# A change to a kernel

A Trainium2 kernel in raw Bass. Each change is traced through the code before it is run; then its result is given, and at the end why.

## The inputs

From the reference program:

~~~python
kernel_name = 'mk_macaron_d1_jaxref_r8_2928b3'
~~~

The reference program's inputs, by name, type and shape:

~~~text
L0_attn_hidden_states: float32 [8, 256, 128]
L0_attn_Wq: float32 [128, 128]
L0_attn_Wk: float32 [128, 128]
L0_attn_Wv: float32 [128, 128]
L0_attn_conv_q: float32 [128, 4]
L0_attn_conv_k: float32 [128, 4]
L0_attn_conv_v: float32 [128, 4]
L0_attn_Wb: float32 [128, 4]
L0_attn_fir_s: float32 [128, 3]
L0_attn_fir_m: float32 [128, 15]
L0_attn_fir_l: float32 [128, 64]
L0_attn_gW1: float32 [2688, 256]
L0_attn_gb1: float32 [256]
L0_attn_gW2: float32 [256, 20]
L0_attn_gb2: float32 [20]
L0_attn_log_tau: float32 [4]
L0_attn_eps_logit: float32 [4, 5]
L0_attn_norm_w: float32 [32]
L0_attn_Wo: float32 [128, 128]
L0_ffn_w1_w: float32 [512, 128]
L0_ffn_w1_s: float32 [512]
L0_ffn_w2_w: float32 [512, 128]
L0_ffn_w2_s: float32 [512]
L0_ffn_h1_w: float32 [512, 512]
L0_ffn_h1_s: float32 [512]
L0_ffn_h2_w: float32 [512, 512]
L0_ffn_h2_s: float32 [512]
L0_ffn_w3_w: float32 [128, 512]
L0_ffn_w3_s: float32 [128]
~~~

## The kernel

This version passes the check below. Parts that the changes do not touch are left out, as marked.

~~~python
from contextlib import ExitStack
import concourse.bass as bass
from concourse import mybir
ALU = mybir.AluOpType
ACT = mybir.ActivationFunctionType
AX_X = mybir.AxisListType.X
F32 = mybir.dt.float32
F32R = mybir.dt.float32r
B, L, D, H, P = 8, 256, 128, 4, 5
DH = D // H
HID = 512
KT = HID // 128
TILE = 512
NT = B * L // TILE
NCH = L // DH
TAPS = 4
PAD = 4
HIST, WIN = 64, 96
LN_EPS, L2_EPS, RMS_EPS = 1e-5, 1e-6, 1e-5
MIX_SPLIT = 24
NRING = 4
def ffn_steps(f):
    last = f == 1
    s = [] if last else [("in", f, 0), ("in", f, 1), ("scan", f, 0)]
    s += [("mean", f, 0), ("mean", f, 1)]
    s += [] if last else [("scan", f, 1)]
    s += [("var", f, 0), ("var", f, 1)]
    s += [] if last else [("flag", f, 0)]
    for a in range(0, NT, 2):
        b = a + 1
        more = a + 2 < NT
        if more and not last:
            s += [("up", f, a), ("flag", f, 1), ("up", f, b)]
        else:
            s += [("up", f, a), ("up", f, b)]
        if more and last:
            s += [("hid1", f, a), ("scale", 2, 1), ("hid1", f, b), ("wo", 2, 2), ("wo", 2, 3), ("hid2", f, a),
                  ("mean", f, 2), ("mean", f, 3), ("var", f, 2), ("var", f, 3), ("hid2", f, b)]
        elif more:
            s += [("hid1", f, a), ("in", f, a + 2), ("in", f, b + 2), ("mean", f, a + 2), ("mean", f, b + 2),
                  ("scan", f, 2), ("hid1", f, b), ("var", f, a + 2), ("var", f, b + 2), ("flag", f, 2), ("hid2", f, a), ("hid2", f, b)]
        elif last:
            s += [("hid1", f, a), ("hid1", f, b), ("hid2", f, a), ("hid2", f, b)]
        else:
            s += [("hid1", f, a), ("mean", 2, 0), ("mean", 2, 1), ("gsum", f, 1), ("hid1", f, b),
                  ("var", 2, 0), ("var", 2, 1), ("hid2", f, a), ("hid2", f, b)]
        s += [("down", f, a), ("down", f, b)]
        s += [("gsum", f, 0)] if more and not last else []
        s += [("out", f, a), ("out", f, b)] if last else []
    return s
def att_steps():
    s = []
    for t in range(NT):
        s.append(("qkv", 2, t))
        if t + 2 < NT:
            s += [("mean", 2, t + 2), ("var", 2, t + 2)]
        if t:
            s.append(("sumsq", 2, t - 1))
    s += [("sumsq", 2, NT - 1), ("gram", 2, 0), ("inverse", 2, 0)]
    s += [("window", 2, i) for i in range(16)]
    s += [("gram", 2, 1), ("inverse", 2, 1)]
    s += [("token", 2, i) for i in range(12)]
    s += [("fir", 2, i) for i in range(16)]
    s += [("chain", 2, n) for n in range(NCH)]
    s += [("stats", 2, 0)]
    for half in range(2):
        s += [("gate", 2, 2 * half + i) for i in range(2)] + [("logit", 2, 2 * half + i) for i in range(2)]
        s += [("soft", 2, 0), ("mix", 2, 0)] if half == 0 else []
    s += [("scale", 2, 0), ("soft", 2, 1), ("wo", 2, 0), ("wo", 2, 1)]
    return s
STEPS = ffn_steps(0) + att_steps() + ffn_steps(1)
RING_A = {"in": 1, "gsum": 1, "up": KT, "hid1": KT, "hid2": KT, "out": 1, "qkv": 4, "window": 1, "token": 1, "fir": 1,
          "gate": 2}
RING_D = {"mean": 1, "flag": 1, "var": 1, "up": KT, "down": 1, "sumsq": 2, "gram": H, "logit": 1, "wo": 1}
def ring_of(step):
    kind, _, i = step
    return RING_A.get(kind, 0), RING_D.get(kind, 0)
def before(kinds, weight=lambda s: 1):
    out, n = {}, 0
    for s in STEPS:
        out[s] = n
        if s[0] in kinds:
            n += weight(s)
    return out, n
ANY = {s[0] for s in STEPS}
A_AT, _ = before(ANY, lambda s: ring_of(s)[0])
D_AT, _ = before(ANY, lambda s: ring_of(s)[1])
LAYERS = ("up", "hid1", "hid2")
SET_AT, _ = before(LAYERS)
USED_AT, _ = before(("hid1", "hid2", "down"))
USERS = [s for s in STEPS if s[0] in ("hid1", "hid2", "down")]
NORM_AT, _ = before(("mean",))
VAR_AT, _ = before(("var",))
UP_AT, _ = before(("up",))
STAT_ORDER = (0, 1, 2, 4, 3)
V = dict(s1=0, s2=4, g1=8, g2=12, s3=16, norm=17, ltau=18, gb2=19, gb1=20, epsl=22,
         atau=28, etau=29, eeps=30, lntau=35, s3h=36, itau=37, eps=38, rest=43, l2eps=44, lneps=45, rmseps=46,
         mtau=47, rt0=55, epsd=48)
NVEC = 27
ARENA = 38912
AO = dict(tinv=0, lmat=2048, tmp=4096, vt=5632, ny=34304, kq=13824, ktok=17920, vtok=19968,
# ... lines 102 to 104 left out
def program(nc, d, out):
    ctx = ExitStack()
    with ctx:
        def sb(name, shape, dt=F32, c=ctx):
            return c.enter_context(nc.sbuf_tensor(name, shape, dt))
        def sem(name):
            return ctx.enter_context(nc.semaphore(name))
        ps_a = [ctx.enter_context(nc.psum_tensor(f"ps_a{i}", [128, 512], F32)) for i in range(NRING)]
        ps_d = ctx.enter_context(nc.psum_tensor("ps_d", [128, NRING, 512], F32))
        x_t = sb("x_t", [128, B * L])
        ident = sb("ident", [128, 128])
        mean_w = sb("mean_w", [128, 128])
# ... lines 117 to 123 left out
        low_max = sb("low_max", [128, 3])
        low_any = sb("low_any", [128, 3], mybir.dt.int32)
# ... lines 126 to 132 left out
        w_f = [sb("w_f0", [128, 5632], F32R, c1)]
# ... lines 134 to 136 left out
        w_in = [sb("w_in0", [128, 5632], F32, c1), wst_1]
# ... lines 138 to 162 left out
        def at(name, *shape):
            n = 1
            for s in shape:
                n *= s
            v = arena[:, AO[name]:AO[name] + n]
            if len(shape) == 1:
                return v
            names = "abcdef"[:len(shape)]
            return v.rearrange(f"p ({' '.join(names)}) -> p {' '.join(names)}", **dict(zip(names, shape)))
        def ln_bufs(f):
            v = {0: ln_0, 1: ln_1, 2: at("ln", 8, TILE)}[f]
            return {k: v[:, 2 * i:2 * i + 2, :] for i, k in enumerate(("xc", "sq", "y", "u"))}
# ... lines 175 to 211 left out
        S = {n: sem(n) for n in names}
# ... lines 213 to 226 left out
        ms, var, rt, t2 = (sm[:, 704 + 32 * k:736 + 32 * k] for k in range(4))
        ny = at("ny", 4, TILE)
        pall = at("paths", P, 64, DH)
        def low_halves(lo, hi):
            return w_in[0][:, lo:hi].bitcast(mybir.dt.int16).rearrange("p (n x) -> p n x", x=2)[:, :, 0]
        def vc(name, i=0, n=1):
            return vec[:, V[name] + i:V[name] + i + n]
        def tile(ap, t):
            return ap[:, t * TILE:(t + 1) * TILE]
        def quarter(ap, i):
            return ap.rearrange("p (x t) -> p x t", t=64)[:, :, 16 * i:16 * i + 16]
        def x_tile(f, i):
            return quarter(x_t[:, :], i) if f == 1 else tile(x_t, i)
        def like_x(f, ap):
            return ap.rearrange("p (x t) -> p x t", t=16) if f == 1 else ap
        def chunked(ap, t):
            g, o = t // 2, 64 * (t % 2)
            return ap[:, NCH * g:NCH * g + NCH, o:o + 64].rearrange("p n (b t) -> p b n t", b=2)
        def plain(ap):
            return ap.rearrange("p (b n t) -> p b n t", b=2, n=NCH)
        def x_ready(e, f, t):
            if f == 0:
                e.wait_ge(S["act_a"], A_AT[("in", 0, t)] + 1)
            elif f == 2:
                e.wait_ge(S["dve_d"], D_AT[("down", 0, t)] + 1)
            else:
                e.wait_ge(S["dve_d"], D_AT[("wo", 2, t)] + 1)
        def part_entry(e, f):
            if f == 2:
                e.wait_ge(S["dve_d"], D_AT[("down", 0, NT - 1)] + 1)
                e.wait_ge(S["act_a"], A_AT[("gsum", 0, 1)] + 1)
                e.wait_ge(S["conv_round"], 1)
        def set_free(e, j):
            if j >= 3:
                user = USERS[j - 3]
                if user[0] == "down":
                    e.wait_ge(S["pe_d"], D_AT[user] + 1)
                else:
                    e.wait_ge(S["pe_a"], A_AT[user] + KT)
        ENTRY = {("qkv", 2, 0): 2}
        def load_weights(e, stage, first, second, rest):
            e.dma_start(stage[:, 0:512], d["w1"]).then_inc(first, 16)
            e.dma_start(stage[:, 512:1024], d["w2"]).then_inc(first, 16)
            for k, o in (("h1", 1024), ("h2", 3072)):
                e.dma_start(stage[:, o:o + 2048].rearrange("p (k n) -> p k n", k=KT),
                            d[k].rearrange("(k p) n -> p k n", p=128)).then_inc(second if k == "h1" else rest, 16)
            e.dma_start(stage[:, 5120:5632].rearrange("p (k n) -> p k n", k=KT),
                        d["w3"].rearrange("(k p) n -> p k n", p=128)).then_inc(rest, 16)
        def load_toep(e, grp):
            for h in range(H):
                rows = bass.AP(d["fir"].tensor, d["fir"].offset + (4 * h + grp) * 384 * 8, [[24, WIN], [8, WIN], [1, 8]])
                e.dma_start(toep[0:WIN, grp % 2, h], rows).then_inc(S[f"ld_t{grp % 2}"], 16)
        def mixture(e, first, end, own, settle):
            r = slice(first, end)
            w = pr64[:, r].rearrange("p t c -> p c t").unsqueeze(3).to_broadcast([128, P, end - first, DH])
            own(e.tensor_tensor(pall[:, :, r], pall[:, :, r], w, ALU.mult))
            settle()
            own(e.tensor_tensor(pall[:, 0:2, r], pall[:, 0:2, r], pall[:, 2:4, r], ALU.add))
            settle()
            own(e.tensor_tensor(paths[0][:, r], paths[0][:, r], paths[1][:, r], ALU.add))
            settle()
            return e.tensor_tensor(paths[0][:, r], paths[0][:, r], paths[4][:, r], ALU.add)
        blk = ctx.enter_context(nc.Block())
        @blk.sync
        def _(e):
# ... lines 292 to 301 left out
            for pair in range(2):
                if pair:
                    e.wait_ge(S["pe_a"], A_AT[("gsum", 0, 0)] + 1)
                for h2 in range(2):
                    r = D + 128 * (2 * pair + h2)
# ... lines 307 to 313 left out
            for grp in (2, 3):
                e.wait_ge(S["pe_a"], A_AT[("fir", 2, 4 * (grp - 2) + 3)] + 1)
                load_toep(e, grp)
            e.wait_ge(S["pe_a"], A_AT[("fir", 2, 15)] + 1)
            load_weights(e, w_in[1], S["ld_w2"], S["ld_h2"], S["ld_h2"])
            for t in range(NT):
                e.wait_ge(S["act_a"], A_AT[("out", 1, t)] + 1)
                for j in range(4):
                    e.dma_start(out_dram[8 * j:8 * j + 8, 16 * t:16 * t + 16, :], store[t][:, j]
# ... lines 323 to 325 left out
        def _(e):
            step = [0]
            def own(ins):
                step[0] += 1
                ins.then_inc(S["pool_step"], 1)
                e.wait_ge(S["pool_step"], step[0])
            own(e.memset(vc("lneps"), LN_EPS))
            e.memset(vc("rt0"), 0.0).then_inc(S["eps_set"], 1)
            own(e.memset(ident[:, :], 0.0))
            own(e.memset(mean_w[:, :], 1.0 / D))
            own(e.memset(vc("l2eps"), L2_EPS))
            own(e.memset(vc("rmseps"), RMS_EPS))
            own(e.affine_select(out=ident[:, :], in_=ident[:, :], compare_op=ALU.not_equal, fill=1.0,
                                base=0, pattern=[[-1, 128]], channel_multiplier=1))
            e.tensor_tensor(cent_w[:, :], ident[:, :], mean_w[:, :], ALU.subtract).then_inc(S["consts"], 1)
            own(e.memset(head_w[:, :], 0.0))
            own(e.memset(pick[:, :], 0.0))
# ... lines 343 to 350 left out
            own(e.tensor_copy(pick[:, 16:20], head_w[:, 0:128:32]))
            e.tensor_scalar(pick[:, 16:19], pick[:, 16:19], 1.0 / DH, None, ALU.mult).then_inc(S["mask_done"], 1)
            e.wait_ge(S["pe_a"], A_AT[("up", 0, NT - 1)] + KT)
            e.wait_ge(S["pe_d"], D_AT[("up", 0, NT - 1)] + KT)
            own(e.memset(xnp[:, 0, :, 0:PAD].bitcast(F32), 0.0))
            e.memset(xnp[:, 1, :, 0:PAD].bitcast(F32), 0.0).then_inc(S["xn_pad"], 1)
# ... lines 357 to 360 left out
            for g in range(2):
                own(e.memset(tinv[:, g], 0.0))
                e.memset(at("tinv", 2, DH * DH)[:, g, 0:DH * DH:DH + 1], 1.0).then_inc(S["eye_done"], 1)
            e.wait_ge(S["pe_a"], A_AT[("fir", 2, 15)] + 1)
            for parity in range(2):
                e.memset(block[:, parity], 0.0).then_inc(S["block_zero"], 1)
# ... lines 367 to 372 left out
        def _(e):
            step = [0]
            def own(ins):
                step[0] += 1
                ins.then_inc(S["act_step"], 1)
            def settle():
                e.wait_ge(S["act_step"], step[0])
# ... lines 380 to 382 left out
            def numbers():
                e.wait_ge(S["ld_vec"], 16)
                own(e.activation(vc("atau"), vc("ltau"), ACT.Abs))
                settle()
                own(e.activation(vc("etau"), vc("atau"), ACT.Exp, scale=-1.0))
                own(e.activation(vc("eeps", 0, P), vc("epsl", 0, P), ACT.Exp, scale=-1.0))
                settle()
                e.activation(vc("lntau"), vc("etau"), ACT.Ln, bias=1.0).then_inc(S["vec_act"], 1)
            def blocks(n):
                if n >= 2:
                    e.wait_ge(S["pe_o"], 2 * (n - 1))
                for q in range(4):
                    r = slice(32 * q, 32 * q + 32)
                    e.activation(block[r, n % 2, :, :, r], alt[r, :, :, n].rearrange("p g h a t -> p (g h) a t"),
                                 ACT.Copy).then_inc(S["act_block"], 1)
            def plain_u(n, g):
                e.wait_ge(S["dve_u"], 2 * n + g + 1)
                if n:
                    e.wait_ge(S["pe_o"], 2 * (n - 1) + g + 1)
                e.activation(u_sb[:, g], ps_a[g][:, 0:128], ACT.Copy).then_inc(S["act_u"], 1)
            def output(n, g):
                e.wait_ge(S["pe_o"], 2 * n + g + 1)
                dst = o_t[:, :].rearrange("p (b t) -> p b t", b=B)[:, 4 * g:4 * g + 4, DH * n:DH * n + DH]
                e.activation(dst, ps_a[2 + g][:, 0:128].rearrange("p (b t) -> p b t", b=4), ACT.Copy
                             ).then_inc(S["act_o"], 1)
            def squares(q):
                if q >= 2:
                    e.wait_ge(S["dve_stat"], q - 1)
                p, half = STAT_ORDER[q // 2], q % 2
                if p == 4:
                    e.wait_ge(S["path4"], 1)
                e.activation(sq_p[:, half], paths[p][:, 32 * half:32 * half + 32], ACT.Square
                             ).then_inc(S["act_stat"], 1)
            for s in STEPS:
                kind, f, i = s
                a, dd = A_AT[s], D_AT[s]
                bank = ps_a[a % NRING]
                if s in ENTRY:
                    part_entry(e, ENTRY[s])
                if kind == "in":
                    e.wait_ge(S["pe_a"], a + 1)
                    e.activation(tile(x_t, i), bank[:, :], ACT.Copy).then_inc(S["act_a"], 1)
                    if s == ("in", 0, 1):
                        e.wait_ge(S["ld_up"], 32)
                        e.activation(w_f[0][:, 0:1024], w_in[0][:, 0:1024], ACT.Copy).then_inc(S["up_round"], 1)
                elif kind == "gsum":
                    r = slice(64 * i, 64 * i + 64)
                    e.wait_ge(S["pe_a"], a + 1)
                    e.activation(gate_s[r, :], bank[r, 0:2 * D], ACT.Copy).then_inc(S["act_a"], 1)
                elif kind == "mean":
                    n = NORM_AT[s]
                    if n >= 2:
                        e.wait_ge(S["dve_xn"], n - 1)
                    e.wait_ge(S["pe_d"], dd + 1)
                    e.activation(lnb[f]["sq"][:, i % 2], ps_d[:, dd % NRING], ACT.Square).then_inc(S["act_sq"], 1)
                elif kind == "var":
                    e.wait_ge(S["pe_d"], dd + 1)
                    own(e.activation(lnb[f]["y"][:, i % 2], ps_d[:, dd % NRING], ACT.Abs_reciprocal_sqrt,
                                     bias=vc("lneps")))
                    settle()
                    e.activation(lnb[f]["sq"][:, i % 2], lnb[f]["y"][:, i % 2], ACT.Square, scale=0.5 ** 0.5).then_inc(S["act_t"], 1)
                    if s == ("var", 0, 1):
                        e.wait_ge(S["ld_h1"], 16)
                        e.activation(w_f[0][:, 1024:3072], w_in[0][:, 1024:3072], ACT.Copy).then_inc(S["h1_round"], 1)
                        e.wait_ge(S["ld_hid"], 32)
                        e.activation(w_f[0][:, 3072:5632], w_in[0][:, 3072:5632], ACT.Copy).then_inc(S["hid_round"], 1)
                elif kind == "up":
                    j = SET_AT[s]
                    if s == ("up", 0, 0):
                        e.wait_ge(S["ld_vec"], 16)
                    set_free(e, j)
                    for m in range(KT + 1):
                        if m < KT:
                            gi = KT * j + m
                            e.wait_ge(S["pe_a"], a + m + 1)
                            if gi >= 4:
                                e.wait_ge(S["dve_lo"], gi - 3)
                            e.activation(gbuf[f][:, gi % 4], ps_a[(a + m) % NRING][:, :], ACT.Silu,
                                         scale=vc("s1", m)).then_inc(S["act_a"], 1)
                        if m:
                            e.wait_ge(S["dve_d"], dd + m)
                            e.activation(acts[f][:, j % 3, 0, m - 1], hbuf[f][:, (m - 1) % 2], ACT.Copy
                                         ).then_inc(S["act_hi"], 1)
                elif s == ("inverse", 2, 1):
                    numbers()
                elif kind in ("hid1", "hid2"):
                    j = SET_AT[s]
                    set_free(e, j)
                    for m in range(KT):
                        gi = KT * j + m
                        sc = vc("g1" if kind == "hid1" else "g2", m)
                        e.wait_ge(S["pe_a"], a + m + 1)
                        e.wait_ge(S["dve_lo"], gi - 3)
                        src = ps_a[(a + m) % NRING]
                        e.activation(gbuf[f][:, gi % 4], src[:, :], ACT.Gelu, scale=sc).then_inc(S["act_step"], 1)
                        step[0] += 1
                        e.activation(acts[f][:, j % 3, 0, m], src[:, :], ACT.Gelu, scale=sc).then_inc(S["act_a"], 1)
                elif kind == "qkv":
                    k2 = i % 2
                    if i >= 2:
                        e.wait_ge(S["dve_nrm"], i - 1)
                    else:
                        e.wait_ge(S["pad_zero"], 1)
                    for w in range(4):
                        e.wait_ge(S["pe_a"], a + w + 1)
                        src = ps_a[(a + w) % NRING][:, :]
                        if w == 2:
                            e.activation(vpad[:, 2 * i:2 * i + 2, HIST:HIST + L],
                                         src.rearrange("p (b t) -> p b t", b=2), ACT.Silu).then_inc(S["act_a"], 1)
                        elif w == 3:
                            e.activation(qs[:, 4 + k2], src, ACT.Tanh, scale=0.5).then_inc(S["act_a"], 1)
                        else:
                            e.activation(qs[:, 2 * w + k2], src, ACT.Silu).then_inc(S["act_a"], 1)
                    e.wait_ge(S["act_a"], a + 2)
                    for w in range(2):
                        e.activation(qs[:, 6 + 2 * w + k2], qs[:, 2 * w + k2], ACT.Square).then_inc(S["act_ss"], 1)
                elif kind == "sumsq":
                    for w in range(2):
                        y = ny[:, 2 * w + i % 2]
                        e.wait_ge(S["pe_d"], dd + w + 1)
                        own(e.activation(y, ps_d[:, (dd + w) % NRING], ACT.Abs_reciprocal_sqrt, bias=vc("l2eps")))
                        settle()
                        e.activation(qs[:, 6 + 2 * w + i % 2], y, ACT.Square, scale=0.5 ** 0.5).then_inc(S["act_nt"], 1)
                elif kind in ("window", "token"):
                    e.wait_ge(S["pe_a"], a + 1)
                    if kind == "window":
                        half, b = i // 8, i % 8
                        e.activation(vt[0:WIN, :, half, 4 * b:4 * b + 4].rearrange("p c w -> p w c"),
                                     bank[0:WIN, :].rearrange("p (w c) -> p w c", w=4), ACT.Copy
                                     ).then_inc(S["act_a"], 1)
                    else:
                        dst = (ktok, vtok, kbtok)[i // 4][:, 4 * (i % 4):4 * (i % 4) + 4, :]
                        e.activation(dst, bank[:, :].rearrange("p (g c) -> p g c", g=4), ACT.Copy
                                     ).then_inc(S["act_a"], 1)
                elif kind == "fir":
                    e.wait_ge(S["pe_a"], a + 1)
                    dst = pall[:, 0:3, :, 2 * i:2 * i + 2][:, :, ::-1, :].rearrange("p f t c -> p c t f")
                    e.activation(dst, bank[:, 0:384].rearrange("p (c x f) -> p c x f", c=2, x=64), ACT.Copy
                                 ).then_inc(S["act_a"], 1)
                elif kind == "chain":
                    n = i
# ... lines 524 to 546 left out
                elif kind == "stats":
# ... lines 548 to 550 left out
                    for half in range(2):
# ... lines 552 to 554 left out
                        if half == 0:
                            e.wait_ge(S["ld_w2"], 32)
                            e.wait_ge(S["ld_h2"], 48)
                            e.activation(w_f[1][:, :], w_in[1][:, 0:5632], ACT.Copy).then_inc(S["w2_round"], 1)
                elif kind == "gate":
                    if i >= 2:
                        e.wait_ge(S["pe_d"], D_AT[("logit", 2, i - 2)] + 1)
                    for m in range(2):
                        e.wait_ge(S["pe_a"], a + m + 1)
                        e.activation(hid[:, i % 2, m], ps_a[(a + m) % NRING][:, :], ACT.Gelu,
                                     bias=vc("gb1", m)).then_inc(S["act_a"], 1)
                elif kind == "soft":
                    e.wait_ge(S["dve_sub"], i + 1)
                    e.activation(ex5[:, i], ex5[:, i], ACT.Exp).then_inc(S["act_exp"], 1)
                elif kind == "scale":
                    e.wait_ge(S["mixed"], 1)
                    e.wait_ge(S["mixed_p"], i + 1)
                    e.activation(o_sq, paths[0][:, 32 * i:32 * i + 32], ACT.Square).then_inc(S["act_osq"], 1)
                    e.wait_ge(S["dve_ms"], i + 1)
                    e.activation(rt, var, ACT.Abs_reciprocal_sqrt).then_inc(S["act_rms"], 1)
                elif kind == "out":
                    e.wait_ge(S["pe_a"], a + 1)
                    e.activation(store[i], bank[:, :].rearrange("p (j c) -> p j c", j=4), ACT.Copy
                                 ).then_inc(S["act_a"], 1)
        @blk.tensor
        def _(e):
            state = dict(chain_over=False)
            def take_a(n):
                if state["chain_over"]:
                    state["chain_over"] = False
                    e.wait_ge(S["act_o"], 2 * NCH)
                    e.wait_ge(S["dve_s"], 2 * (NCH - 1))
                    e.wait_ge(S["act_w"], 2 * (NCH - 1))
                if n >= NRING:
                    e.wait_ge(S["act_a"], n - NRING + 1)
                return ps_a[n % NRING]
            def take_d(n):
                if n >= NRING:
                    e.wait_ge(S["dve_d"], n - NRING + 1)
                return ps_d[:, n % NRING]
            any_low = {}
            def if_low(which, layer, s):
                if which not in any_low:
                    n = ("up", "hid1", "hid2").index(which)
                    e.wait_ge(S["dve_d"], D_AT[("flag", 0, n)] + 1)
                    any_low[which] = e.value_load(low_any[0:1, n:n + 1], min_val=0, max_val=1)
                with e.If(any_low[which] > 0):
                    layer(s, True)
                with e.If(any_low[which] < 1):
                    layer(s, False)
            def products(bank, f, r, acts_hi, acts_lo, low, start, stop):
                hi, lo = (acts_hi.bitcast(F32), acts_lo.bitcast(F32)) if low else (acts_hi, acts_lo)
                w = w_in[f][:, r] if low else w_f[f][:, r]
                e.matmul(bank, w, hi, start=start, stop=False)
                return e.matmul(bank, w, lo, start=False, stop=stop)
            def up(s, low):
                kind, f, i = s
                x = xn_f[f][:, i % 2]
                for m in range(KT):
                    for bank, o, done in ((take_a(A_AT[s] + m)[:, :], 0, "pe_a"), (take_d(D_AT[s] + m), 512, "pe_d")):
                        r = slice(o + 128 * m, o + 128 * m + 128)
                        products(bank, f, r, x[:, 0], x[:, 1], low, True, True).then_inc(S[done], 1)
            def down(s, low):
                kind, f, i = s
                c, bank = USED_AT[s], take_d(D_AT[s])
                x = acts[f][:, c % 3]
                for k in range(KT):
                    e.wait_ge(S["dve_lo"], KT * c + k + 1)
                    r = slice(5120 + 128 * k, 5120 + 128 * k + 128)
                    last = products(bank, f, r, x[:, 0, k], x[:, 1, k], low, k == 0, k == KT - 1)
                last.then_inc(S["pe_d"], 1)
            def hidden(s, low):
                kind, f, i = s
                a, c = A_AT[s], USED_AT[s]
                o = 1024 if kind == "hid1" else 3072
                for m in range(KT):
                    bank = take_a(a + m)
                    for k in range(KT):
# ... lines 633 to 635 left out
                        last = products(bank[:, :], f, r, acts[f][:, c % 3, 0, k], acts[f][:, c % 3, 1, k], low,
                                        k == 0, k == KT - 1)
                    last.then_inc(S["pe_a"], 1)
            def start_u(n, g):
                e.wait_ge(S["act_block"], 4 * (n + 1))
                if n:
                    e.wait_ge(S["act_u"], 2 * (n - 1) + g + 1)
                for h in range(H):
                    c = slice(32 * h, 32 * h + 32)
                    last = e.matmul(ps_a[g][:, c], block[:, n % 2, 4 * g + h, 0, :], vtok[:, NCH * g + n, c],
                                    start=h == 0, stop=not n, skip_group_check=True)
                if not n:
                    last.then_inc(S["pe_p"], 1)
            def finish_u(n, g):
                e.wait_ge(S["dve_s"], 2 * (n - 1) + g + 1)
                e.wait_ge(S["act_w"], 2 * (n - 1) + g + 1)
                for b in range(4):
                    c = slice(32 * b, 32 * b + 32)
                    last = e.matmul(ps_a[g][c, 0:128], w_t[:, n % 2, g, c], s_sb[:, (n - 1) % 2, 4 * g + b, :],
                                    start=False, stop=True, skip_group_check=True)
                last.then_inc(S["pe_p"], 1)
            def next_s(n, g):
                e.wait_ge(S["dve_u"], 2 * n + g + 1)
                e.matmul(ps_d[:, g, :].rearrange("p (b c) -> p b c", b=4), ktok[:, NCH * g + n, :], u_exp[:, g],
                         start=n == 0, stop=True, skip_group_check=True).then_inc(S["pe_s"], 1)
            def output(n, g):
                e.wait_ge(S["act_u"], 2 * n + g + 1)
# ... lines 663 to 675 left out
            for s in STEPS:
                kind, f, i = s
                a, dd = A_AT[s], D_AT[s]
                if kind == "in":
                    e.wait_ge(S["ld_x" if i < 2 else "ld_x2"], 32)
                    bank = take_a(a)
                    for j in range(4):
                        last = e.transpose(bank[:, 128 * j:128 * j + 128], iobuf_0[:, i, j, :], ident[:, :])
                    last.then_inc(S["pe_a"], 1)
                elif kind == "gsum":
                    bank = take_a(a)
                    e.wait_ge(S["ld_gate"], 32 * (i + 1))
                    e.wait_ge(S["mask_done"], 1)
                    for p in range(P):
                        for h2 in range(2):
                            r = slice(64 * i + 32 * h2, 64 * i + 32 * h2 + 32)
                            last = e.matmul(bank[r, 0:2 * D], pick[:, 16 - 4 * p:48 - 4 * p], g_rows[:, h2, p],
                                            start=p == 0, stop=p == P - 1)
                    last.then_inc(S["pe_a"], 1)
                elif kind == "mean":
                    x_ready(e, f, i)
                    e.matmul(like_x(f, take_d(dd)), cent_w[:, :], x_tile(f, i), start=True, stop=True
                             ).then_inc(S["pe_d"], 1)
                elif kind == "var":
                    e.wait_ge(S["act_sq"], NORM_AT[("mean", f, i)] + 1)
                    e.matmul(take_d(dd), mean_w[:, :], lnb[f]["sq"][:, i % 2], start=True, stop=True
                             ).then_inc(S["pe_d"], 1)
                elif kind == "up":
                    if i == 0:
                        e.wait_ge(S["w2_round" if f else "up_round"], 1)
                    e.wait_ge(S["dve_xn"], VAR_AT[("var", f, i)] + 1)
                    if_low("up", up, s)
                elif kind in ("hid1", "hid2"):
                    if s == ("hid1", 0, 0):
                        e.wait_ge(S["h1_round"], 1)
                    if s == ("hid2", 0, 0):
                        e.wait_ge(S["hid_round"], 1)
                    if_low(kind, hidden, s)
                elif kind == "flag":
                    e.wait_ge(S["low_seen"], i + 1)
                    e.matmul(take_d(dd)[:, 0:1], mean_w[:, :], low_max[:, i:i + 1], start=True, stop=True
                             ).then_inc(S["pe_d"], 1)
                elif kind == "down":
                    if_low("hid2", down, s)
                elif kind == "qkv":
                    if i == 0:
                        e.wait_ge(S["xn_pad"], 1)
                    e.wait_ge(S["dve_xn"], VAR_AT[("var", 2, i)] + 1)
                    for w in range(4):
                        bank = take_a(a + w)[:, :].rearrange("p (b t) -> p b t", b=2)
                        todo = [(w * TAPS + j, 1 + j) for j in range(TAPS)] if w < 3 else [(12, PAD)]
                        todo = [(ww, o, hw, hx) for ww, o in todo for hw, hx in ((0, 0), (0, 1), (1, 0))]
                        for n, (ww, o, hw, hx) in enumerate(todo):
                            last = e.matmul(bank, conv_w[:, hw, ww], xnp[:, hx, 2 * i:2 * i + 2, o:o + L],
                                            start=n == 0, stop=n == len(todo) - 1)
                        last.then_inc(S["pe_a"], 1)
                elif kind == "sumsq":
                    for w in range(2):
                        e.wait_ge(S["act_ss"], 2 * i + w + 1)
                        e.matmul(take_d(dd + w), head_w[:, :], qs[:, 6 + 2 * w + i % 2], start=True, stop=True
                                 ).then_inc(S["pe_d"], 1)
                elif kind in ("window", "token"):
                    if s == ("window", 2, 0):
                        e.wait_ge(S["act_a"], A_AT[("qkv", 2, NT - 1)] + 3)
                        e.wait_ge(S["pad_zero"], 1)
                    bank = take_a(a)
                    for w in range(4):
                        if kind == "window":
                            o = DH * (2 * w + i // 8)
                            last = e.transpose(bank[0:WIN, 128 * w:128 * w + 128], vpad[:, i % 8, o:o + WIN], ident[:, :])
                        else:
                            src = (kn, vb, kq[:, 0])[i // 4][:, 4 * (i % 4) + w, :]
                            last = e.transpose(bank[:, 128 * w:128 * w + 128], src, ident[:, :])
                    last.then_inc(S["pe_a"], 1)
                elif kind == "gram":
                    e.wait_ge(S["dve_nrm"], NT * (i + 1) // 2)
                    for h in range(H):
                        bank = take_d(dd + h)
                        r = slice(32 * h, 32 * h + 32)
                        for n in range(NCH):
                            for b in range(4):
                                c = slice(32 * b, 32 * b + 32)
                                last = e.matmul(bank[c, 64 * n:64 * n + 64].rearrange("p (a t) -> p a t", a=2),
                                                kn[r, NCH * i + n, c], kq[r, :, NCH * i + n, c],
                                                start=True, stop=True)
                        last.then_inc(S["pe_d"], 1)
                elif kind == "fir":
                    grp = i // 4
                    if i == 0:
                        e.wait_ge(S["act_a"], A_AT[("token", 2, 11)])
                    if i % 4 == 0:
                        e.wait_ge(S[f"ld_t{grp % 2}"], 64 * (grp // 2 + 1))
                    bank = take_a(a)
                    for c2 in range(2):
                        for half in range(2):
                            for h in range(H):
                                dl = (2 * i + c2) % 8
                                o = 192 * c2 + WIN * (1 - half)
                                last = e.matmul(bank[32 * h:32 * h + 32, o:o + WIN],
                                                vt[0:WIN, DH * h + 2 * i + c2, half, :], toep[0:WIN, grp % 2, h, :, dl],
                                                start=True, stop=True)
                    last.then_inc(S["pe_a"], 1)
                elif kind == "chain":
                    n = i
                    if n == 0:
                        e.wait_ge(S["act_a"], a)
                        e.wait_ge(S["dve_d"], dd)
                        start_u(0, 0)
                        start_u(0, 1)
# ... lines 785 to 808 left out
                elif kind == "gate":
                    e.wait_ge(S["st_turned"], i + 1)
                    for m in range(2):
# ... lines 812 to 817 left out
                        e.matmul(bank.rearrange("p (x t) -> p x t", t=16), gate_s[:, c], quarter(st_t, i),
                                 start=False, stop=True).then_inc(S["pe_a"], 1)
                elif kind == "logit":
                    bank = take_d(dd)
                    if i == 0:
                        e.wait_ge(S["ld_late"], 32)
                    for m in range(2):
                        e.wait_ge(S["act_a"], A_AT[("gate", 2, i)] + m + 1)
                        last = e.matmul(bank, gate_2[:, m, :], hid[:, i % 2, m], start=m == 0, stop=m == 1)
                    last.then_inc(S["pe_d"], 1)
                elif kind == "wo":
                    e.wait_ge(S["o_turned"], i + 1)
                    e.matmul(take_d(dd), wo_w[:, :], o_c[:, i % 2], start=True, stop=True).then_inc(S["pe_d"], 1)
                elif kind == "out":
                    e.wait_ge(S["dve_d"], D_AT[("down", 1, i)] + 1)
                    bank = take_a(a)
                    for j in range(4):
                        last = e.transpose(bank[:, 128 * j:128 * j + 128], fin[:, i % 2, 128 * j:128 * j + 128], ident[:, :])
                    last.then_inc(S["pe_a"], 1)
        @blk.vector
        def _(e):
            step = [0]
            def own(ins):
                step[0] += 1
                ins.then_inc(S["dve_step"], 1)
            def settle():
                e.wait_ge(S["dve_step"], step[0])
            def numbers():
                e.wait_ge(S["vec_act"], 1)
                own(e.tensor_scalar(vc("mtau"), vc("ltau"), 0.0, 0.5, ALU.max, ALU.add))
                own(e.tensor_scalar(vc("epsd", 0, P), vc("eeps", 0, P), 1.0, 5.0, ALU.add, ALU.mult))
                settle()
                own(e.tensor_tensor(vc("mtau"), vc("mtau"), vc("lntau"), ALU.add))
                own(e.reciprocal(vc("eps", 0, P), vc("epsd", 0, P)))
                settle()
                own(e.reciprocal(vc("itau"), vc("mtau")))
                own(e.tensor_reduce(vc("rest"), vc("eps", 0, P), AX_X, ALU.add))
                settle()
                own(e.tensor_scalar(vc("rest"), vc("rest"), -1.0, 1.0, ALU.mult, ALU.add))
# ... lines 857 to 872 left out
            def refine(bank, half_y2, y, centred, src, eps, out, shape, done, freed):
                own(e.scalar_tensor_tensor(out=half_y2, in0=bank, scalar=eps, in1=half_y2, op0=ALU.add, op1=ALU.mult))
                e.scalar_tensor_tensor(out=src, in0=centred, scalar=-1.0, in1=y, op0=ALU.mult, op1=ALU.mult
                                       ).then_inc(S["dve_d"], done)
                e.wait_ge(S["dve_d"], freed)
                settle()
                for o, h, v in zip(out, shape(half_y2), shape(src)):
                    own(e.scalar_tensor_tensor(out=o, in0=h, scalar=1.5, in1=v, op0=ALU.subtract, op1=ALU.mult))
            def spread_u(n, g):
                e.wait_ge(S["pe_p"], 2 * n + g + 1)
                e.tensor_tensor(u_exp[:, g], ps_a[g][:, 0:128].unsqueeze(1).to_broadcast([128, 4, 128]),
                                head_w[:, 0:128:32].unsqueeze(2).to_broadcast([128, 4, 128]), ALU.mult
                                ).then_inc(S["dve_u"], 1)
            def mask_s(n, g):
                e.wait_ge(S["pe_s"], 2 * n + g + 1)
                if n:
                    e.wait_ge(S["pe_o"], 2 * (n - 1) + g + 1)
                e.tensor_tensor(s_sb[:, n % 2, 4 * g:4 * g + 4, :], ps_d[:, g, :].rearrange("p (b c) -> p b c", b=4),
                                head_w[:, :].unsqueeze(1).to_broadcast([128, 4, 128]), ALU.mult
                                ).then_inc(S["dve_s"], 1)
            def sums(q):
                p, r = STAT_ORDER[q // 2], slice(32 * (q % 2), 32 * (q % 2) + 32)
                own(e.tensor_reduce(st[:, r, 4 * p], paths[p][:, r], AX_X, ALU.add))
            def turn_stats(half):
                e.wait_ge(S["act_norm"], half + 1)
                settle()
                for q in (2 * half, 2 * half + 1):
                    r = slice(16 * q, 16 * q + 16)
                    e.transpose(st_t[:, :].rearrange("p (x t) -> p t x", t=64)[:, r],
                                st[:, r].rearrange("p t c -> p (t c)")).then_inc(S["st_turned"], 1)
            def absolute_sums(q):
                p, r = STAT_ORDER[q // 2], slice(32 * (q % 2), 32 * (q % 2) + 32)
                own(e.tensor_reduce(st[:, r, 4 * p + 2], paths[p][:, r], AX_X, ALU.add, apply_absolute_value=True))
            def square_sums(q):
                p, r = STAT_ORDER[q // 2], slice(32 * (q % 2), 32 * (q % 2) + 32)
                e.wait_ge(S["act_stat"], q + 1)
                e.tensor_reduce(st[:, r, 4 * p + 1], sq_p[:, q % 2], AX_X, ALU.add).then_inc(S["dve_stat"], 1)
            for s in STEPS:
# ... lines 911 to 916 left out
                elif kind == "var":
# ... lines 918 to 924 left out
                    if s == ("var", 2, 0):
                        e.wait_ge(S["pe_a"], A_AT[("up", 0, NT - 1)] + KT)
                        e.wait_ge(S["pe_d"], D_AT[("up", 0, NT - 1)] + KT)
                    if f == 2:
                        hi, lo = (xnp[:, part, 2 * i:2 * i + 2, PAD:PAD + L] for part in range(2))
                        u = b["u"].rearrange("p (b t) -> p b t", b=2)
                    else:
                        if i >= 2:
                            e.wait_ge(S["pe_d"], D_AT[("up", f, i - 2)] + KT)
                        hi, lo, u = xn_f[f][:, i % 2, 0], xn_f[f][:, i % 2, 1], b["u"]
                    own(e.tensor_copy(hi, u))
                    settle()
                    e.tensor_tensor(lo, u, hi.bitcast(F32), ALU.subtract).then_inc(S["dve_xn"], 1)
                elif kind == "up":
                    j = SET_AT[s]
                    set_free(e, j)
                    for m in range(KT + 1):
                        if m < KT:
                            e.wait_ge(S["pe_d"], dd + m + 1)
                            e.wait_ge(S["act_a"], a + m + 1)
                            if KT * j + m >= 2:
                                e.wait_ge(S["dve_lo"], KT * j + m - 1)
                            e.scalar_tensor_tensor(out=hbuf[f][:, m % 2], in0=ps_d[:, (dd + m) % NRING],
                                                   scalar=vc("s2", m), in1=gbuf[f][:, (KT * j + m) % 4],
                                                   op0=ALU.mult, op1=ALU.mult).then_inc(S["dve_d"], 1)
                        if m:
                            e.wait_ge(S["act_hi"], UP_AT[s] * KT + m)
                            e.tensor_tensor(acts[f][:, j % 3, 1, m - 1], hbuf[f][:, (m - 1) % 2],
                                            acts[f][:, j % 3, 0, m - 1].bitcast(F32), ALU.subtract
                                            ).then_inc(S["dve_lo"], 1)
                    if s == ("up", 0, 1):
                        own(e.tensor_scalar(vc("s3h"), vc("s3"), 0.5, None, ALU.mult))
                elif kind == "scan":
                    lo, hi = ((0, 1024), (1024, 3072), (3072, 5632))[i]
                    e.wait_ge(S[("ld_up", "ld_h1", "ld_hid")[i]], (32, 16, 32)[i])
                    e.tensor_reduce(low_max[:, i:i + 1], low_halves(lo, hi), AX_X, ALU.max,
                                    apply_absolute_value=True).then_inc(S["low_seen"], 1)
                elif kind == "flag":
                    e.wait_ge(S["pe_d"], dd + 1)
                    e.tensor_scalar(low_any[:, i:i + 1], ps_d[:, dd % NRING, 0:1], 0.0, None, ALU.is_gt
                                    ).then_inc(S["dve_d"], 1)
                elif kind in ("hid1", "hid2"):
                    j = SET_AT[s]
                    for m in range(KT):
                        e.wait_ge(S["act_a"], a + m + 1)
                        e.tensor_tensor(acts[f][:, j % 3, 1, m], gbuf[f][:, (KT * j + m) % 4],
                                        acts[f][:, j % 3, 0, m].bitcast(F32), ALU.subtract).then_inc(S["dve_lo"], 1)
                    if s == ("hid2", 0, 1):
                        projections()
                elif kind == "down":
                    e.wait_ge(S["pe_d"], dd + 1)
                    if f == 1 and i >= 2:
                        e.wait_ge(S["pe_a"], A_AT[("out", 1, i - 2)] + 1)
                    e.scalar_tensor_tensor(out=like_x(f, fin[:, i % 2] if f == 1 else tile(x_t, i)),
                                           in0=like_x(f, ps_d[:, dd % NRING]), scalar=vc("s3h"), in1=x_tile(f, i),
                                           op0=ALU.mult, op1=ALU.add).then_inc(S["dve_d"], 1)
                elif kind == "sumsq":
                    k2 = i % 2
                    e.wait_ge(S["act_a"], A_AT[("qkv", 2, i)] + 4)
                    own(e.tensor_scalar(qs[:, 4 + k2], qs[:, 4 + k2], 0.5, 0.5, ALU.mult, ALU.add))
                    settle()
                    beta = qs[:, 4 + k2].rearrange("p (b t) -> p b t", b=2)
                    own(e.tensor_tensor(chunked(vb, i),
                                        vpad[:, 2 * i:2 * i + 2, HIST:HIST + L].rearrange("p b (n t) -> p b n t", n=NCH),
                                        plain(qs[:, 4 + k2]), ALU.mult))
                    for w in range(2):
                        src, t, y = qs[:, 2 * w + k2], qs[:, 6 + 2 * w + k2], ny[:, 2 * w + k2]
                        e.wait_ge(S["act_nt"], 2 * i + w + 1)
                        refine(ps_d[:, (dd + w) % NRING], t, y, src, src, L2_EPS,
                               [chunked(kq[:, 1] if w == 0 else kn, i)[:, b] for b in range(2)],
                               lambda ap: [plain(ap)[:, b] for b in range(2)], 1, dd + w + 1)
# ... lines 996 to 998 left out
                elif kind == "gram":
                    mk = mask[:, :, :].rearrange("p a t -> p (a t)").unsqueeze(1).to_broadcast([128, NCH, 64])
                    for h in range(H):
                        e.wait_ge(S["pe_d"], dd + h + 1)
                        e.tensor_tensor(alt[:, i, h].rearrange("p n a t -> p n (a t)"),
                                        ps_d[:, (dd + h) % NRING].rearrange("p (n x) -> p n x", n=NCH), mk, ALU.mult
                                        ).then_inc(S["dve_d"], 1)
                elif kind == "inverse":
                    e.wait_ge(S["dve_d"], dd)
                    e.wait_ge(S["eye_done"], i + 1)
                    at_a = alt[:, i, :, :, 0, :].rearrange("p h n t -> p t (h n)")
# ... lines 1010 to 1056 left out
                elif kind == "logit":
                    if i == 0:
                        numbers()
                    e.wait_ge(S["pe_d"], dd + 1)
                    e.tensor_scalar(quarter(lg, i), ps_d[:, dd % NRING].rearrange("p (x t) -> p x t", t=16),
                                    vc("gb2"), vc("itau"), ALU.add, ALU.mult).then_inc(S["dve_d"], 1)
                elif kind == "soft":
                    r = slice(32 * i, 32 * i + 32)
                    e.wait_ge(S["dve_d"], dd)
                    own(e.transpose(pl[:, r].rearrange("p t c -> p (t c)"),
                                    lg[:, :].rearrange("p (x t) -> p t x", t=64)[:, r]))
                    settle()
                    lo5 = pl[:, r, 0:P]
                    def per_token(v):
                        return v.unsqueeze(2).to_broadcast([128, 32, P])
# ... lines 1072 to 1087 left out
                elif kind == "scale":
# ... lines 1089 to 1091 left out
                    settle()
                    e.tensor_scalar(var, ms, 1.0 / DH, RMS_EPS, ALU.mult, ALU.add).then_inc(S["dve_ms"], 1)
                    e.wait_ge(S["act_rms"], i + 1)
                    own(e.tensor_tensor(t2, rt, rt, ALU.mult))
# ... lines 1096 to 1105 left out
                    for q in (2 * i, 2 * i + 1):
                        if i:
                            e.wait_ge(S["pe_d"], D_AT[("wo", 2, q - 2)] + 1)
                        e.transpose(o_c[:, q % 2].rearrange("p (x t) -> p t x", t=16),
                                    paths[0][:, 16 * q:16 * q + 16].rearrange("p t c -> p (t c)")
                                    ).then_inc(S["o_turned"], 1)
                elif kind == "wo":
                    e.wait_ge(S["pe_d"], dd + 1)
                    e.tensor_tensor(quarter(x_t[:, :], i), quarter(x_t[:, :], i),
                                    ps_d[:, dd % NRING].rearrange("p (x t) -> p x t", t=16), ALU.add
                                    ).then_inc(S["dve_d"], 1)
_OUT = (B * L, D)
def lay_out(x):
    import numpy as np
    def cols(name):
        return np.asarray(x[name]).reshape(-1, 128).T
    a = {k: np.asarray(v) for k, v in x.items()}
    fir = np.zeros((D, 128, 3), np.float32)
# ... lines 1124 to 1130 left out
    vec = [cols("L0_ffn_w1_s"), cols("L0_ffn_w2_s"), cols("L0_ffn_h1_s"), cols("L0_ffn_h2_s"), cols("L0_ffn_w3_s"),
           np.tile(a["L0_attn_norm_w"], H)[:, None], np.repeat(a["L0_attn_log_tau"], DH)[:, None],
# ... lines 1133 to 1143 left out
def kernel(**inputs):
    import concourse.bacc as bacc
    from concourse.bass_utils import run_bass_kernel_spmd
    nc = bacc.Bacc("TRN2", target_bir_lowering=False, num_devices=1)
    arrays = lay_out(inputs)
    d = {k: nc.dram_tensor("in_" + k, v.shape, mybir.dt.from_np(v.dtype), kind="ExternalInput").ap() for k, v in arrays.items()}
    out = nc.dram_tensor("y", _OUT, F32, kind="ExternalOutput").ap()
    program(nc, d, out)
    r = run_bass_kernel_spmd(nc, [{"in_" + k: v for k, v in arrays.items()}], core_ids=[0])
    return r.results[0]["y"].reshape(B, L, D)
~~~

## The check

Each version is built for the chip and then run in the instruction-level simulator with its race detector on. The run must end, and the outputs must be finite and agree with the reference within bounds. A version can fail by a data race, a semaphore race, a deadlock, NaN or inf, wrong values, a read of memory that it has not written, or a refusal by the build. The simulator fills memory that was never written with NaN and refuses most reads of bytes that still belong to an earlier tile. The race detector takes semaphore waits and drains, with what follows from them, as order. Queue order serves between TensorE's matmuls and transposes, except in the row-tile case below; on another engine it does not order a compute instruction's write after an earlier compute instruction's read, whatever the distance. It also counts as data races, when nothing orders them, two engines on one PSUM bank and 32-partition quadrant, reads included; two matmuls from different row tiles of one tiling mode into one bank and quadrant; and two Pool instructions in which different Q7 cores both read or both write the same 16 partitions, the cores being counted from each operand's start partition. A wait on an engine's compute instruction covers its earlier compute instructions. Most reads of SBUF or PSUM bytes last written under another tensor's name are refused, padding included.

## Change 1, to the kernel above

~~~diff
--- before.py
+++ after.py
@@ -23,14 +23,13 @@
     last = f == 1
     s = [] if last else [("in", f, 0), ("in", f, 1), ("scan", f, 0)]
     s += [("mean", f, 0), ("mean", f, 1)]
-    s += [] if last else [("scan", f, 1)]
+    s += [] if last else [("flag", f, 0), ("scan", f, 1)]
     s += [("var", f, 0), ("var", f, 1)]
-    s += [] if last else [("flag", f, 0)]
     for a in range(0, NT, 2):
         b = a + 1
         more = a + 2 < NT
         if more and not last:
-            s += [("up", f, a), ("flag", f, 1), ("up", f, b)]
+            s += [("up", f, a), ("up", f, b), ("flag", f, 1)]
         else:
             s += [("up", f, a), ("up", f, b)]
         if more and last:
@@ -69,9 +68,9 @@
     s += [("scale", 2, 0), ("soft", 2, 1), ("wo", 2, 0), ("wo", 2, 1)]
     return s
 STEPS = ffn_steps(0) + att_steps() + ffn_steps(1)
-RING_A = {"in": 1, "gsum": 1, "up": KT, "hid1": KT, "hid2": KT, "out": 1, "qkv": 4, "window": 1, "token": 1, "fir": 1,
+RING_A = {"in": 1, "flag": 1, "gsum": 1, "up": KT, "hid1": KT, "hid2": KT, "out": 1, "qkv": 4, "window": 1, "token": 1, "fir": 1,
           "gate": 2}
-RING_D = {"mean": 1, "flag": 1, "var": 1, "up": KT, "down": 1, "sumsq": 2, "gram": H, "logit": 1, "wo": 1}
+RING_D = {"mean": 1, "var": 1, "up": KT, "down": 1, "sumsq": 2, "gram": H, "logit": 1, "wo": 1}
 def ring_of(step):
     kind, _, i = step
     return RING_A.get(kind, 0), RING_D.get(kind, 0)
@@ -442,10 +441,9 @@
                     settle()
                     e.activation(lnb[f]["sq"][:, i % 2], lnb[f]["y"][:, i % 2], ACT.Square, scale=0.5 ** 0.5).then_inc(S["act_t"], 1)
                     if s == ("var", 0, 1):
+                        own(e.activation(vc("rt0"), vc("lneps"), ACT.Silu))
                         e.wait_ge(S["ld_h1"], 16)
                         e.activation(w_f[0][:, 1024:3072], w_in[0][:, 1024:3072], ACT.Copy).then_inc(S["h1_round"], 1)
-                        e.wait_ge(S["ld_hid"], 32)
-                        e.activation(w_f[0][:, 3072:5632], w_in[0][:, 3072:5632], ACT.Copy).then_inc(S["hid_round"], 1)
                 elif kind == "up":
                     j = SET_AT[s]
                     if s == ("up", 0, 0):
@@ -465,6 +463,12 @@
                                          ).then_inc(S["act_hi"], 1)
                 elif s == ("inverse", 2, 1):
                     numbers()
+                    if s == ("up", 0, 1):
+                        e.wait_ge(S["ld_hid"], 32)
+                        e.activation(w_f[0][:, 3072:5632], w_in[0][:, 3072:5632], ACT.Copy).then_inc(S["hid_round"], 1)
+                elif kind == "flag":
+                    e.wait_ge(S["pe_a"], a + 1)
+                    e.activation(low_any[:, i:i + 1], bank[:, 0:1], ACT.Copy, scale=128.0).then_inc(S["act_a"], 1)
                 elif kind in ("hid1", "hid2"):
                     j = SET_AT[s]
                     set_free(e, j)
@@ -596,8 +600,8 @@
             def if_low(which, layer, s):
                 if which not in any_low:
                     n = ("up", "hid1", "hid2").index(which)
-                    e.wait_ge(S["dve_d"], D_AT[("flag", 0, n)] + 1)
-                    any_low[which] = e.value_load(low_any[0:1, n:n + 1], min_val=0, max_val=1)
+                    e.wait_ge(S["act_a"], A_AT[("flag", 0, n)] + 1)
+                    any_low[which] = e.value_load(low_any[0:1, n:n + 1], min_val=0, max_val=2 ** 23)
                 with e.If(any_low[which] > 0):
                     layer(s, True)
                 with e.If(any_low[which] < 1):
@@ -713,8 +717,8 @@
                     if_low(kind, hidden, s)
                 elif kind == "flag":
                     e.wait_ge(S["low_seen"], i + 1)
-                    e.matmul(take_d(dd)[:, 0:1], mean_w[:, :], low_max[:, i:i + 1], start=True, stop=True
-                             ).then_inc(S["pe_d"], 1)
+                    e.matmul(take_a(a)[:, 0:1], mean_w[:, :], low_max[:, i:i + 1], start=True, stop=True
+                             ).then_inc(S["pe_a"], 1)
                 elif kind == "down":
                     if_low("hid2", down, s)
                 elif kind == "qkv":
@@ -959,10 +963,6 @@
                     e.wait_ge(S[("ld_up", "ld_h1", "ld_hid")[i]], (32, 16, 32)[i])
                     e.tensor_reduce(low_max[:, i:i + 1], low_halves(lo, hi), AX_X, ALU.max,
                                     apply_absolute_value=True).then_inc(S["low_seen"], 1)
-                elif kind == "flag":
-                    e.wait_ge(S["pe_d"], dd + 1)
-                    e.tensor_scalar(low_any[:, i:i + 1], ps_d[:, dd % NRING, 0:1], 0.0, None, ALU.is_gt
-                                    ).then_inc(S["dve_d"], 1)
                 elif kind in ("hid1", "hid2"):
                     j = SET_AT[s]
                     for m in range(KT):
~~~

### Trace

1. The diff, hunk by hunk.
 - `ffn_steps`: ("flag",0,0) moves from after the vars to before ("scan",0,1); ("flag",0,1) moves from between the first two `up` steps to after both.
 - `RING_A` and `RING_D`: a flag now takes one `ps_a` slot instead of one `ps_d` slot, so the targets on `act_a`, `pe_a`, `dve_d` and `pe_d` shift.
 - ACT `var`: gains a Silu from `lneps` into `rt0`; loses the `ld_hid` wait, the copy of `w_f[0][:, 3072:5632]` and the `hid_round` increment.
 - ACT, after `numbers()`: that copy with its wait and increment, under `if s == ("up", 0, 1)`; then a new `flag` branch writing `low_any`.
 - PE `if_low`: waits on `act_a`; max_val becomes 2 ** 23.
 - PE `flag`: `take_a(a)` and `pe_a`.
 - DVE: the `flag` branch, with its `pe_d` wait and `dve_d` increment, is removed.

2. Step order and counts, part 0. The order is now in0, in1, scan0, mean0, mean1, flag0, scan1, var0, var1, up0, up1, flag1, hid1 of 0, in2, in3, mean2, mean3, scan2, hid1 of 1, var2, var3, flag2, hid2 of 0. A_AT: in0 = 0, in1 = 1, flag0 = 2, up0 = 3, up1 = 7, flag1 = 11, hid1 of 0 = 12, in2 = 16, in3 = 17, hid1 of 1 = 18, flag2 = 22, hid2 of 0 = 23. D_AT: mean0 = 0, mean1 = 1, var0 = 2, var1 = 3, up0 = 4, up1 = 8. Every flag makes one `pe_a` increment on PE and one `act_a` increment on ACT, matching its weight of 1. DVE makes none, matching the D weight of 0.

3. Could flag0 block, since PE meets it earlier? PE waits `low_seen` >= 1. DVE issues scan0 before its var work, needing only `ld_up` >= 32. The matmul goes to `ps_a[2]`; take_a(2) has no wait. ACT passes in0, in1 and the two squares (`pe_d` 1 and 2, both issued by PE before flag0), then waits `pe_a` >= 3. `up` on PE waits `act_a` >= 3, supplied by that activation. No cycle.

4. flag1: PE needs `low_seen` >= 2 from scan1, which DVE runs before var0. take_a(11) waits `act_a` >= 8, met once ACT has done up1's first tile (3 + 4 + 1). ACT reads `ps_a[3]` after `pe_a` >= 12, and PE's hid1 waits `act_a` >= 12. flag2: `low_seen` >= 3 from scan2, take_a(22) waits `act_a` >= 19, ACT waits `pe_a` >= 23. Each wait points to earlier work, and the bank is passed by semaphore both ways.

5. Legality and value of the new flag activation. ScalarE may read PSUM fp32 and it writes SBUF `low_any`, int32. `mean_w` is 1/128, and the sum of 128 maxima of absolute int16 values is at most 128 * 32768 = 2^22; times 1/128 times 128 gives that integer, exact in fp32 and under 2 ** 23. The `If` pair tests > 0 and < 1, so any positive integer selects the first and zero the second. `value_load` follows the `act_a` wait. This place is sound.

6. The Silu into `rt0`: is the column written or read unordered? Pool writes `rt0` with `eps_set`, after `lneps`, which was made complete by `own`. ACT's wait for it would be in its left-out opening lines; the passing var already reads `lneps` on ACT, so an order to the `lneps` memset exists. Whether it is through `eps_set`, which would also cover `rt0`, is not visible. An earlier ACT touch of `rt0` would be covered by the `settle()` of that same var. `V` gives column 55 to `rt0` alone, apart from the spans of the multi-column names, and `mtau` at 47 and `epsd` at 48 to 52 do not reach it. No fault follows from the printed lines.

7. The moved copy: on which step does ACT run it? Indentation decides. The chain reads
 `elif s == ("inverse", 2, 1):`
 `    numbers()`
 `    if s == ("up", 0, 1):`
 The `if` stands at the depth of `numbers()`, so it is inside the inverse branch. There `s` is ("inverse",2,1), and the comparison with ("up",0,1) is False. For s = ("up",0,1) itself, the preceding `elif kind == "up":` is taken, and that body ends with the `act_hi` increments. The block is therefore emitted on no step: no wait on `ld_hid`, no copy, no `hid_round` increment.

8. Does anything else raise `hid_round`? The only printed increment in the old code was in the ("var",0,1) body, now removed. The `up_round` and `h1_round` increments are separate names. The left-out ACT ranges are the opening, the chain body and parts of stats; the last two come after part 0 in STEPS, so ACT cannot reach them before the consumer described next. The left-out opening is unchanged; an increment there would have let the wait pass before the copy in the passing version, so nothing points to one.

9. The consumer, on PE:
 `if s == ("hid2", 0, 0):`
 `    e.wait_ge(S["hid_round"], 1)`
 This stands before `if_low`, outside both `If` branches, so the data cannot skip it. PE reaches it with `hid_round` at 0, after hid1 of 0 and 1, the vars and flag2. It has produced `pe_a` = 23: 2 for in0 and in1, 1, 4, 4, 1, 4, 2, 4, 1.

10. What do the others do then? ACT at hid2 of 0 has a = 23 and waits `pe_a` >= 24, which only PE's first hid2 tile gives. DVE at hid2 of 0 waits `act_a` >= 24, which only that ACT tile gives. Pool waits for `up` of tile NT - 1 before zeroing `xnp`, and PE never gets there. SP waits for gsum. Nothing moves on.

11. Could a race be met before the stop? The earlier hid1 reads `w_f[0][:, 1024:3072]` or `w_in[0]` there, behind `h1_round`, which is kept with its `ld_h1` wait. `up` reads 0:1024 behind `up_round`. scan2 keeps its own wait on `ld_hid` >= 32. The unrounded columns 3072:5632 would be read only by hid2 and down, beyond the blocked wait. Bank use on `ps_a` closes by steps 3 and 4; the freed `ps_d` slots use the same `take_d` rule with consistent counts.

12. Weighing: the flag move, its value range and its ring counts hold. The certain fault is the misplaced block in step 7, independent of schedule and data. The forecast is a hang, with PE held at `hid_round` >= 1 on ("hid2",0,0). The remaining doubt is the unseen order of `rt0`, which could only add a race, and builder behaviour.

Verdict before the run: it deadlocks (chance of passing: 2 in 100).

### Result

The version deadlocked.

~~~text
DeadlockException: Deadlock detected!
simulate(): machine quiescent with 17 timeline(s) still parked — deadlock:
  core 0 I-1515: parked on SemWait { wait: SyncWait { sync_type: semaphore, id: 119, ant_name: Some("hid_round"), wait_mode: sem_ge_imm, wait_value: Some(1), wait_reg: None }, receive_overhead_ns: 12 }
  core 0 I-166: parked on SemWait { wait: SyncWait { sync_type: semaphore, id: 123, ant_name: Some("pe_a"), wait_mode: sem_ge_imm, wait_value: Some(40), wait_reg: None }, receive_overhead_ns: 8 }
  core 0 I-325: parked on SemWait { wait: SyncWait { sync_type: semaphore, id: 123, ant_name: Some("pe_a"), wait_mode: sem_ge_imm, wait_value: Some(24), wait_reg: None }, receive_overhead_ns: 4 }
  core 0 I-4990: parked on SemWait { wait: SyncWait { sync_type: semaphore, id: 124, ant_name: Some("act_a"), wait_mode: sem_ge_imm, wait_value: Some(24), wait_reg: None }, receive_overhead_ns: 7 }
[cut]
~~~

## Trying a fix

Steps 7 to 10 found it: PE parks on `hid_round` >= 1, ACT on `pe_a` 24, DVE on `act_a` 24, Pool on `pe_a` 40 = 36 + KT. The block must sit in the `up` branch, where `s` can equal ("up", 0, 1), after its loop.

~~~diff
--- before.py
+++ after.py
@@ -462,9 +462,9 @@
                             e.activation(acts[f][:, j % 3, 0, m - 1], hbuf[f][:, (m - 1) % 2], ACT.Copy
                                          ).then_inc(S["act_hi"], 1)
-                elif s == ("inverse", 2, 1):
-                    numbers()
                     if s == ("up", 0, 1):
                         e.wait_ge(S["ld_hid"], 32)
                         e.activation(w_f[0][:, 3072:5632], w_in[0][:, 3072:5632], ACT.Copy).then_inc(S["hid_round"], 1)
+                elif s == ("inverse", 2, 1):
+                    numbers()
                 elif kind == "flag":
                     e.wait_ge(S["pe_a"], a + 1)
~~~

ACT now emits the copy once, after the second `up` step and before flag1, so `hid_round` reaches 1 before PE needs it at ("hid2", 0, 0). `ld_hid` depends only on loads, so no new cycle is seen. No ring count changes. What remains is what the hang hid, among it any later use of `rt0` in left-out lines, and whether the `low_any` conversion gave the right values. Both look sound, so a pass is expected. Chance of passing: 86 in 100.

The patched version passed the check.

The run confirms that with the copy in ACT's `up` branch `hid_round` is raised and no second fault shows in the check; the patched version was not run on a chip. The patch cures the fault and gives up no part of the change. Under `("var", 0, 1)` the block should also raise `hid_round` in time (not run), but that takes back its move. "`ld_hid` depends only on loads" guesses at left-out SP lines.

## Why change 1 failed

A `wait_ge` for 1 or more can be met only by an increment that the built program contains. Here `if s == ("up", 0, 1):` stood inside `elif s == ("inverse", 2, 1):`, whose own test already fixes `s`, so the copy and its `hid_round` increment were never emitted. Before the change the block stood under `("var", 0, 1)`, a step that ACT runs before PE's hid2. The Trainium skill's page "Debugging Trainium Hangs" lists unsatisfiable semaphore waits as a cause of hangs, so a chip would hang too (not run).

The trace in hindsight. The forecast was right. Step 7 decided it by reading the indentation; steps 9 and 10 gave the parked waits, and their recount agrees with the message.

One phrase in step 11 is too wide: columns 3072:5632 "would be read only by hid2 and down" holds for `w_f[0]`, but scan2 also reads those columns of `w_in[0]` through `low_halves`, as that step's own preceding sentence implies.

Steps 6 and 8 leaned on left-out ACT lines. The message confirms step 8. The patched version keeps the Silu into `rt0` and the flag path on ACT, so the check accepts both there; a chip is not settled by that.

To carry over. When a block carrying a semaphore increment is moved within an if/elif chain over steps, check that the new enclosing branch can be taken for the step its inner test names, and that its engine can reach the increment without needing anything that comes after the wait on it.
